# A change to a kernel

A Trainium2 kernel in raw Bass. Each change is traced through the code before it is run; then its result is given, and at the end why.

## The inputs

From the reference program:

~~~python
kernel_name = 'mk_cond_seq_d2_seqx_r4_63f1ce'
~~~

The reference program's inputs, by name, type and shape:

~~~text
x: float32 [64, 64, 256]
cond_256: float32 [64, 64]
L0_cond_attn_gamma_w: float32 [256, 64]
L0_cond_attn_beta_w: float32 [256, 64]
L0_cond_W_q: float32 [256, 256]
L0_cond_W_k: float32 [256, 256]
L0_cond_W_v: float32 [256, 256]
L0_cond_W_o: float32 [256, 256]
L0_cond_attn_alpha_w: float32 [256, 64]
L0_cond_ffn_gamma_w: float32 [256, 64]
L0_cond_ffn_beta_w: float32 [256, 64]
L0_cond_gate_w: float32 [1024, 256]
L0_cond_hidden_w: float32 [1024, 256]
L0_cond_out_w: float32 [256, 1024]
L0_cond_out_b: float32 [256]
L0_cond_ffn_alpha_w: float32 [256, 64]
L1_cond_weight: float32 [256]
L1_cond_bias: float32 [256]
L1_cond_lin_w: float32 [256, 64]
L1_cond_lin_b: float32 [256]
~~~

## The kernel

This version passes the check below. Parts that the changes do not touch are left out, as marked.

~~~python
from contextlib import ExitStack
import numpy as np
import concourse.bass as bass
from concourse import mybir
F32, F32R, BF16, I32 = mybir.dt.float32, mybir.dt.float32r, mybir.dt.bfloat16, mybir.dt.int32
ALU, ACT, AX = mybir.AluOpType, mybir.ActivationFunctionType, mybir.AxisListType
P = 128
B, L, D = 64, 64, 256
HEADS, DH = 16, 16
DT = 64
HID = 4 * D
KD = D // P
SEQ = 8
TOK = SEQ * L
GROUPS = B // SEQ
TT = TOK // P
G = 2
J = 4
CH = HID // P
SCALE = (HEADS / D) ** 0.5
EPS_RMS, EPS_LN = 1e-6, 1e-5
NEWTON = 3
# ... lines 23 to 37 stand in the diff
FIRST_TABLES, OTHER_TABLES = (GA, BA), (GF, BF)
TABLE_BANK = {FIRST_TABLES: 3, OTHER_TABLES: 0}
TABLE_SLOT = {FIRST_TABLES: 0, OTHER_TABLES: 2}
SLOT = {GA: 0, BA: 1, GF: 2, BF: 3}
R_AA, R_AF, R_B, R_SHIFT = range(4)
C_ID, C_PAR, C_PAIR, C_NEG, C_BLK, C_SEL = 0, 128, 130, 132, 134, 166
C_END = C_SEL + G * SEQ * 2
# ... lines 45 to 56 left out
def build(nc, x, xT, condT, tabT, linT, linb, lnw, lnb, wqkT, wvT, woT, ghT, outT, outb_dram,
          consts, out):
    with ExitStack() as ctx:
        def sb(name, shape, dt=F32):
            return ctx.enter_context(nc.sbuf_tensor(name, shape, dt))
        def sem(name):
            return ctx.enter_context(nc.semaphore(name))
# ... lines 64 to 66 left out
        wqk = sb("wqk", [P, 2, KD, 2 * D], F32R)
# ... lines 68 to 71 left out
        tabs = sb("tabs", [P, len(SLOT), KD, B])
# ... lines 73 to 75 left out
        xn = sb("xn", [P, KD, TOK])
        rs_row = sb("rs_row", [P, TOK])
        xs = sb("xs", [P, 2, KD, TOK], F32R)
        qpar = sb("qpar", [P, G, SEQ, 2, L], BF16)
        kpar = sb("kpar", [P, G, SEQ, 2, L])
        qpair = sb("qpair", [P, G, 2, TOK])
        kpair = sb("kpair", [P, G, 2, TOK], BF16)
# ... lines 83 to 102 left out
        mv = sb("mv", [P, TT, 2])
        mean_rs = sb("mean_rs", [P, TT])
        nt1 = sb("nt1", [P, 3, 2, TT])
        nt2 = sb("nt2", [P, 3, TT])
        banks = ctx.enter_context(nc.psum_tensor("banks", [P, 8, 512], F32))
# ... lines 108 to 118 left out
        v_kept, v_swapped = (a[:, :, :].rearrange("p k n -> p (k n)") for a in (xn, work_c))
        max_t = banks[:, 6, :].bitcast(BF16)[:, 0:L]
        ld_tables, ld_lin, ld_x, ld_xt, ld_rs, ld_res, ld_aa, ld_af, ld_b, ld_shift = map(
            sem, ("ld_tables", "ld_lin", "ld_x", "ld_xt", "ld_rs", "ld_res", "ld_aa", "ld_af", "ld_b", "ld_shift"))
        ld_stage = [sem("ld_stage%d" % n) for n in range(9)]
        out_stored, rows_stored, rs_stored = map(sem, ("out_stored", "rows_stored", "rs_stored"))
        zeroed, selectors_ready = sem("zeroed"), sem("selectors_ready")
        tables_mm, rows_mm, tables_ready, identb_ready, setup_dve, setup_act, setup_pool = map(
            sem, ("tables_mm", "rows_mm", "tables_ready", "identb_ready", "setup_dve", "setup_act", "setup_pool"))
        stage_hi, stage_lo = sem("stage_hi"), sem("stage_lo")
        k_mm, q_mm, v_mm, s_mm, mt_mm, st_mm, den_mm, o_mm, xt_mm, op_mm, x2t_mm, gate_mm, hidden_mm, out_mm = map(
            sem, ("k_mm", "q_mm", "v_mm", "s_mm", "mt_mm", "st_mm", "den_mm", "o_mm", "xt_mm", "op_mm", "x2t_mm",
                  "gate_mm", "hidden_mm", "out_mm"))
        x0_steps, x0_hi, x0_lo = map(sem, ("x0_steps", "x0_hi", "x0_lo"))
        qpair_ready, ld_linw = sem("qpair_ready"), sem("ld_linw")
        k_ready, q_ready, v_out, v_moved, v_ready, max_ready, negmax_ready, p_ready = map(
            sem, ("k_ready", "q_ready", "v_out", "v_moved", "v_ready", "max_ready", "negmax_ready", "p_ready"))
        nt1_set, x_stats, norm1_steps, xs_scaled, xn_gamma, xn_scaled, xn_beta, xs_hi, xs_lo = map(
            sem, ("nt1_set", "x_stats", "norm1_steps", "xs_scaled", "xn_gamma", "xn_scaled", "xn_beta", "xs_hi", "xs_lo"))
        o_steps, o_hi, o_lo, x2_steps, x2_stats, norm2_steps, x2n_scaled = map(
            sem, ("o_steps", "o_hi", "o_lo", "x2_steps", "x2_stats", "norm2_steps", "x2n_scaled"))
        x2_gamma, x2_beta, x2s_hi, x2s_lo = map(sem, ("x2_gamma", "x2_beta", "x2s_hi", "x2s_lo"))
        first_beta = sem("first_beta")
        tanh_ready, h_steps, h_hi, h_lo = map(sem, ("tanh_ready", "h_steps", "h_hi", "h_lo"))
        x2_kept, x3_steps, ln_stats, ln_mean, ln_scaled, final_steps = map(
# ... lines 144 to 150 stand in the diff
        W = KD * TOK
        stage = (flat(x2n), flat(x2g)[:, 0:W // 2], flat(x2g)[:, W // 2:W], flat(x2), flat(act_t), flat(x2c),
                 flat(row_af), flat(row_b), flat(x2c))
        def ktiles(a):
            return a.rearrange("(k p) n -> p k n", p=P)
        chunks = [(ktiles(w), parts[:, 0], parts[:, 1]) for w, parts in ((wqkT, wqk), (wvT, wv), (woT, wo))]
        EARLY = len(chunks)
        for k in range(KD):
            for h in range(2):
                cols = slice(HID * h, HID * h + HID)
                chunks.append((ktiles(ghT)[:, k, cols], gh[:, 0, k, cols], gh[:, 1, k, cols]))
        for h in range(2):
            cs = slice(CH // 2 * h, CH // 2 * h + CH // 2)
# ... lines 164 to 167 left out
        def later(g):
            return not isinstance(g, int) or g > 0
        def is_last(g):
            return isinstance(g, int) and g == GROUPS - 1
        def rowed(g):
            return not isinstance(g, int) or g > 1
# ... lines 174 to 177 left out
            return (6, 2, 4)[n % 3]
        def x3_half(h):
            return banks[:, h, :].rearrange("p (t n) -> p t n", t=2)
# ... lines 181 to 195 stand in the diff
            return tabs[:, SLOT[t], :, bass.ds(g * SEQ, SEQ)].unsqueeze(3).to_broadcast([P, KD, SEQ, L])
        def by_seq(ap):
            return ap.rearrange("p k (b t) -> p k b t", b=SEQ)
        def by_token(ap):
            return ap.rearrange("p (b t) -> p b t", b=SEQ)
        x_v = x.rearrange("(g c b) t f -> g (b t) c f", g=GROUPS, c=TT)
        x_run = x.rearrange("(g b) (q r) f -> g (b q) r f", g=GROUPS, r=TT)
        xT_v = xT.rearrange("(k p) (g n) -> g p k n", k=KD, g=GROUPS)
# ... lines 204 to 207 left out
        passes = [(k, a, b) for a, b in ((0, 0), (1, 0), (0, 1)) for k in range(KD)]
        RS = 1 + 3 * NEWTON
        XS, LS = TT + 1, 2 * TT + 1
        N2 = 1 + RS
        X2, X3, FS = 4, 2, 2
        block = ctx.enter_context(nc.Block())
        @block.sync
        def _(sp):
# ... lines 216 to 219 left out
            def load_x(g):
                if not rowed(g):
                    if g:
                        sp.wait_ge(xt_mm, 1)
                    sp.dma_start(xtok[:, :, :], x_v[g]).then_inc(ld_x, 16)
                    return
                if isinstance(g, int):
                    sp.wait_ge(xt_mm, 2)
                sp.wait_ge(x_stats, XS * g)
                sp.dma_start(xtok[:, :, :], x_run[g]).then_inc(ld_x, 16)
            def load_xt(g):
                sp.wait_ge(v_ready, 4 * g)
                sp.dma_start(xn[:, :, :], xT_v[g]).then_inc(ld_xt, 16)
# ... lines 233 to 242 left out
            def load_rows(dst, r, g, done):
                for b in range(2):
                    sp.dma_start(dst[64 * b:64 * b + 64, :, :],
                                 rows_v[r][g][b:b + 1].to_broadcast([L, TT, D])).then_inc(done, 16)
            def load_aa(g):
                load_rows(row_aa, R_AA, g, ld_aa)
            def load_af(f):
                if later(f):
                    sp.wait_ge(x3_steps, X3 * f)
# ... lines 252 to 260 left out
            def move_v(g):
                sp.wait_ge(v_out, 2 * g + 1)
                for e in range(2):
                    sp.dma_start(v_swapped[64 * e:64 * e + 64], v_kept[64 - 64 * e:128 - 64 * e])\
                        .then_inc(v_moved, 16)
# ... lines 266 to 280 left out
            load_stage(4)
            load_stage(5)
# ... lines 283 to 291 stand in the diff
            move_v(1)
            def step(i, first=False):
# ... lines 294 to 338 left out
        def _(pe):
            mm = nc.tensor.matmul
            def warm_up(operand, n, bank=1):
                for _ in range(n):
                    mm(banks[:, bank, :], operand[:, 0:P], operand, start=True, stop=True)
            def setup_tables(names):
                pe.wait_ge(ld_tables, LD_TABLE)
                for i, t in enumerate(names):
                    for k in range(KD):
                        c = (i * KD + k) * B
# ... lines 349 to 355 left out
                mm(banks[0:B, 2, 0:D], cond, linw, start=True, stop=True)
                mm(banks[0:B, 2, D:2 * D], cond, tabw[:, AA, :], start=True, stop=True).then_inc(rows_mm, 1)
# ... lines 358 to 364 stand in the diff
                        pe.wait_ge(xs_scaled, 2)
# ... lines 366 to 384 stand in the diff
                else:
                    pe.wait_ge(stage_hi, 1)
                    pe.wait_ge(x0_hi, 1)
                project_qk(g, 1, 4, k_mm)
            def q_proj(g):
                if rowed(g):
                    pe.wait_ge(k_ready, 4 * g + 4)
                elif not later(g):
                    pe.wait_ge(tables_ready, 3)
                project_qk(g, 0, bank_of_q(g), q_mm)
            def v_proj(g):
                base = bank_of_v(g)
                if not later(g):
                    pe.wait_ge(stage_hi, 2)
                    pe.wait_ge(stage_lo, 2)
                elif not isinstance(g, int) or g > 1:
                    pe.wait_ge(h_steps, 2 * CH * (g - 1))
# ... lines 402 to 407 stand in the diff
                        last = mm(banks[:, base + t // 2, D * (t % 2):D * (t % 2) + D],
# ... lines 409 to 418 stand in the diff
                    if n == 0:
                        pe.wait_ge(q_ready, 2)
                    if n == 1:
                        pe.wait_ge(q_ready, 4)
# ... lines 423 to 425 left out
                elif n == 0:
                    pe.wait_ge(q_ready, 4 * g + 2)
                elif n == 1:
                    pe.wait_ge(q_ready, 4 * g + 4)
# ... lines 430 to 432 left out
                if n == 0:
                    pe.wait_ge(k_ready, 4 * g + 2)
                h, base = n // 2, bank_of_s(g, n)
# ... lines 436 to 442 left out
            def transpose_max(g):
                if not later(g):
                    pe.wait_ge(v_out, 1)
# ... lines 446 to 453 left out
            def add_max(g, n, start):
                h, base = n // 2, bank_of_st(g, n)
# ... lines 456 to 462 left out
            def products(g, n, start):
                h, base = n // 2, bank_of_st(g, n)
# ... lines 465 to 475 left out
            def first_scores(m):
# ... lines 477 to 481 left out
                elif m >= 2:
                    pe.wait_ge(p_ready, m - 1)
                products(0, n, True)
                add_max(0, n, False).then_inc(st_mm, 1)
            def scores(g, h):
                if h == 0:
                    wait_for_scores(g)
                else:
                    fed = 3 if is_last(g) else 5
                    pe.wait_ge(p_ready, 4 * g + 1)
# ... lines 492 to 496 left out
            def attend(g, h):
                pe.wait_ge(p_ready, 4 * g + 2 * h + 2)
# ... lines 499 to 501 left out
                if not h:
                    pe.wait_ge(v_ready, 4 * g + 4)
# ... lines 504 to 507 left out
                for b in range(SEQ):
                    for j in range(J):
                        last = mm(banks[32 * j:32 * j + 32, o_bank, L * b:L * b + L], vblk[:, b, J * h + j],
                                  pt[:, b, j, :], start=True, stop=True)
                last.then_inc(o_mm, 1)
            def first_sums(m):
                h, part = FIRST_ORDER[m]
# ... lines 515 to 520 stand in the diff
                last.then_inc(den_mm if part else den_first, 1)
            def first_values(m):
                h, part = FIRST_ORDER[m]
                if m == 0:
                    pe.wait_ge(v_ready, 4)
                if part:
                    pe.wait_ge(o_steps, h + 1)
                for b in range(4):
                    n = 4 * part + b
                    for j in range(J):
                        last = mm(banks[32 * j:32 * j + 32, FIRST_O[h], L * n:L * n + L], vblk[:, n, J * h + j],
                                  pt[:, 4 * h + b, j, :], start=True, stop=True)
                last.then_inc(o_mm if part else o_first, 1)
            def o_proj(g):
# ... lines 535 to 541 left out
                if not later(g):
                    pe.wait_ge(stage_lo, 3)
                    for half, hi, lo in ((0, o_hi_first, o_lo_first), (1, o_hi, o_lo)):
                        pe.wait_ge(hi, 2)
# ... lines 546 to 552 stand in the diff
                    return
                pe.wait_ge(o_hi, 2 * g + 2)
                tile(0, range(4))
# ... lines 556 to 561 left out
            def transpose_x2(g):
                for t in range(TT):
                    pe.wait_ge(x2n_scaled, TT * g + t + 1)
                    for k in range(KD):
# ... lines 566 to 569 left out
            def gate_hidden(f, c, alternate=False):
                base, back = (2 + 2 * (c % 2), 2) if alternate else (2, 1)
                if c == 0:
                    if not later(f):
                        pe.wait_ge(stage_lo, EARLY + 4)
                    if not alternate:
                        pe.wait_ge(v_out, 2 * f + 2)
                    pe.wait_ge(x2s_hi, KD * f + 1)
# ... lines 578 to 582 left out
                for part, n in steps:
# ... lines 584 to 586 left out
                    if c == 0 and part == 0 and n == 1:
                        pe.wait_ge(x2s_hi, KD * f + KD)
# ... lines 589 to 611 left out
            def gate_hidden_half(g, blocks):
                steps = [(n, part, i) for n in blocks for part in range(2) for i in range(6)]
                if 0 in blocks:
                    pe.wait_ge(x2s_hi, KD * g + KD)
                    steps.sort(key=lambda step: step[2] >= 4)
                for n, part, i in steps:
                    base, half, c = half_base(n), n // CH, n % CH
# ... lines 619 to 623 left out
                    if n == 0 and part == 0 and b:
                        pe.wait_ge(x2s_lo, KD * g + k + 1)
# ... lines 626 to 630 left out
            def ffn_out_half(g, n):
                half, c = n // CH, n % CH
                h = half_slot(hs, n)
                if n == 0:
                    pe.wait_ge(x3_steps, X3 * g)
                pe.wait_ge(h_hi, CH * g + n + 1)
                for a, b in ((0, 0), (1, 0), (0, 1)):
                    if b:
                        pe.wait_ge(h_lo, CH * g + n + 1)
                    for t in range(2):
                        last = mm(banks[:, half, D * t:D * t + D], h[:, b, P * t:P * t + P], wout[:, a, c, :],
# ... lines 642 to 652 stand in the diff
                q_proj(g)
            def first():
                k_proj(0)
                q_proj(0)
                v_proj(0)
                scores_for_max(0, 0)
                scores_for_max(0, 1)
                scores_for_max(0, 2)
# ... lines 661 to 666 stand in the diff
                transpose_max(0)
                first_scores(0)
                first_scores(1)
                first_sums(0)
                first_values(0)
                first_sums(1)
                first_scores(2)
                first_values(1)
# ... lines 675 to 681 stand in the diff
            def main(g):
                f = g - 1
# ... lines 684 to 690 stand in the diff
                scores_for_max(g, 3)
                gate_hidden(f, 2)
                pe.wait_ge(max_ready, 4 * g + 4)
# ... lines 694 to 702 left out
                pe.wait_ge(p_ready, 4 * g + 4)
# ... lines 704 to 766 left out
        def _(act):
            def cut_hi(n):
                act.wait_ge(ld_stage[n], 16)
                nc.scalar.activation(chunks[n][1], stage_view(n), ACT.Copy).then_inc(stage_hi, 1)
            def setup_identity():
                act.wait_ge(ld_tables, LD_TABLE)
                for e in range(2):
                    nc.scalar.activation(identb[64 * e:64 * e + 64, :], ident[64 * e:64 * e + 64, 64 * e:64 * e + 64],
                                         ACT.Copy).then_inc(identb_ready, 1)
            def x0_split():
                for k, done in ((0, x0_hi), (1, xs_hi)):
                    act.wait_ge(x0_steps, 2 * k + 2)
                    nc.scalar.activation(xs[:, 0, k], xn[:, k, :], ACT.Copy).then_inc(done, 1)
            def xs_split(g):
                act.wait_ge(xn_beta, g)
# ... lines 782 to 796 stand in the diff
                act.wait_ge(q_mm, g + 1)
                for h in (1, 0):
                    if h == 0:
                        act.wait_ge(q_ready, 4 * g + 2)
# ... lines 801 to 806 stand in the diff
                base = -(V_EARLY // 2) if rest else bank_of_v(g)
                src = banks[:, base + tiles[0] // 2:base + tiles[-1] // 2 + 1, :].rearrange("p k n -> p (k n)")
                skip = D * (tiles[0] % 2)
                nc.scalar.activation(v_kept[:, D * tiles[0]:D * (tiles[-1] + 1)], src[:, skip:skip + D * len(tiles)],
                                     ACT.Copy).then_inc(v_out, 1)
            def place_v(g, src, same):
                by_tile = vblk[:, :, :, :, :].rearrange("p (t s) j e d -> p t s j e d", s=2)
                v = src.rearrange("p (t j e d) -> p t j e d", t=TT, e=2, d=DH)
                for e in range(2):
                    r = slice(64 * e, 64 * e + 64)
                    nc.scalar.activation(by_tile[r, :, e if same else 1 - e, :, e, :], v[r, :, :, e, :], ACT.Copy)\
                        .then_inc(v_ready, 1)
            def place_v_kept(g):
                act.wait_ge(v_out, 2 * g + 1)
                place_v(g, v_kept, True)
            def place_v_swapped(g):
                act.wait_ge(v_moved, 32 * g + 32)
# ... lines 824 to 830 left out
            def hidden_hi(f, c):
# ... lines 832 to 834 left out
                nc.scalar.activation(hs[:, c % 2, 0, :], act_t[:, c % 2, :], ACT.Copy).then_inc(h_hi, 1)
            def first_exp(m):
                h, part = FIRST_ORDER[m]
                act.wait_ge(st_mm, m + 1)
                if part:
                    act.wait_ge(o_first, h + 1)
                exp_of(bank_of_st(0, 2 * h + part), 4 * h)
# ... lines 842 to 845 left out
            def exp_of(base, b):
                nc.scalar.activation(pt[:, b:b + 4].rearrange("p b (a j) q -> p a b (j q)", a=2),
                                     banks[:, base:base + 2, :].rearrange("p a (b n) -> p a b n", b=4), ACT.Exp,
                                     scale=SCALE).then_inc(p_ready, 1)
            def o_split(g, h):
                act.wait_ge(o_steps, 4 * g + 2 * h + 2)
                nc.scalar.activation(os_[:, 0, h, :], work_c[:, 1, :], ACT.Copy).then_inc(o_hi, 1)
            def first_o_split(m):
                h, part = FIRST_ORDER[m]
# ... lines 855 to 873 stand in the diff
                        act.wait_ge(x2_beta, KD * g + k)
                    else:
                        act.wait_ge((x2_beta, first_beta)[k], 1)
                    nc.scalar.activation(x2s[:, 0, k], x2g[:, k, :], ACT.Copy).then_inc(x2s_hi, 1)
            def scale_x3(f, tiles=range(TT), src=final):
                act.wait_ge(ln_mean, f + 1)
                for t in tiles:
                    nc.scalar.activation(final[:, t, :], src[:, t, :], ACT.Identity,
                                         scale=nt1[:, 1, 1, t:t + 1], bias=mean_rs[:, t:t + 1])\
                        .then_inc(ln_scaled, 1)
            def feed_half(g, n):
# ... lines 885 to 888 left out
                nc.scalar.activation(a, banks[:, half_base(n), 0:HALF], ACT.Tanh, scale=0.5).then_inc(tanh_ready, 1)
                act.wait_ge(h_steps, 2 * CH * g + 2 * n + 2)
                act.wait_ge(out_mm, free)
                nc.scalar.activation(half_slot(hs, n)[:, 0, :], a, ACT.Copy).then_inc(h_hi, 1)
            def feed(f, c, base=2):
                tanh(f, c, base)
# ... lines 895 to 901 stand in the diff
                cut_hi(0)
                cut_hi(1)
                setup_identity()
                x0_split()
                nc.scalar.activation(sel[:, :, :].rearrange("p c (e k) -> p (c e) k", e=2),
                                     cst[:, C_SEL:C_SEL + 2 * G * SEQ].unsqueeze(2).to_broadcast([P, 2 * G * SEQ, L]),
                                     ACT.Copy).then_inc(selectors_ready, 1)
                act.wait_ge(setup_dve, SETUP_TANH)
                nc.scalar.activation(cvec, cvec, ACT.Tanh).then_inc(setup_act, 1)
                cut_hi(2)
                pair_k(0, range(2))
# ... lines 913 to 941 stand in the diff
                if not later(f):
                    cut_hi(8)
# ... lines 944 to 1005 left out
        def _(dve):
# ... lines 1007 to 1068 left out
            def scale_shift_xn(g, k, steps, n):
                o = by_token(banks[:, 4 + k, :])
                dve.wait_ge(xt_mm, g + 1)
                V.tensor_tensor(o, o, table(GA, g, k), ALU.mult).then_inc(steps, 1)
                dve.wait_ge(steps, n + 1)
                return V.tensor_tensor(by_token(xn[:, k, :]), o, table(BA, g, k), ALU.add)
# ... lines 1075 to 1078 left out
            def q_out(g):
                base = bank_of_q(g)
# ... lines 1081 to 1087 left out
            def max_over_keys(g, n):
                dve.wait_ge(s_mm, 4 * g + n + 1)
                base = bank_of_s(g, n)
# ... lines 1091 to 1133 left out
            def cut_hi(n):
                dve.wait_ge(ld_stage[n], 16)
                V.tensor_copy(chunks[n][1], stage_view(n)).then_inc(stage_hi_dve, 1)
# ... lines 1137 to 1194 left out
            def feed_half(g, n):
                a = half_slot(act_t, n)
                base = half_base(n)
# ... lines 1198 to 1218 left out
            def stats_half(g, h):
                tiles = slice(2 * h, 2 * h + 2)
                done = LS * g + 5 * h
# ... lines 1222 to 1225 left out
                dve.wait_ge(ln_stats, done + 4)
                V.tensor_scalar(nt1[:, 0, 1, tiles], mv[:, tiles, 1], EPS_LN, None, ALU.add).then_inc(ln_stats, 1)
# ... lines 1228 to 1234 left out
            def newton_half(g, h, rounds):
                for r in rounds:
                    newton(norm1_steps, RS * (g + 3 + h), r, *root_of(h))
            def finish_half(g):
                x3 = x3_half(1)
                for t in range(2):
                    V.scalar_tensor_tensor(out=x3[:, t, :], in0=x3[:, t, :], scalar=mv[:, 2 + t, 0:1],
                                           in1=w2[:, :], op0=ALU.subtract, op1=ALU.mult).then_inc(last_dve, 1)
                dve.wait_ge(ld_shift, 32 * g + 32)
                dve.wait_ge(out_stored, 16 * g)
                for t in range(2):
                    dve.wait_ge(last_dve, t + 1)
                    V.scalar_tensor_tensor(out=final[:, 2 + t, :], in0=x3[:, t, :],
                                           scalar=nt1[:, 1, 1, 2 + t:3 + t], in1=shift[:, 2 + t, :], op0=ALU.mult,
# ... lines 1249 to 1253 left out
            def first():
# ... lines 1255 to 1258 left out
                dve.wait_ge(x_stats, XS * 2)
                rsqrt_both(1)
                q_out(0)
# ... lines 1262 to 1267 stand in the diff
                    for h in range(2):
                        first_reciprocal(2 * part + h)
# ... lines 1270 to 1280 left out
            def main(g, ln=True):
# ... lines 1282 to 1292 left out
                if ln:
                    dve.wait_ge(x3_steps, X3 * g - X3)
# ... lines 1295 to 1318 left out
            def last(g):
# ... lines 1320 to 1342 left out
                for n in range(1, BLOCKS):
                    feed_half(g, n)
                    if n == 3:
                        dve.wait_ge(x3_steps, X3 * g)
# ... lines 1347 to 1349 left out
                    if n == 5:
                        dve.wait_ge(ln_stats, LS * g)
                        rsqrt_seed(norm1_steps, RS * (g + 2), nt1[:, 0, 1, :], nt1[:, 1, 1, :])
                        newton(norm1_steps, RS * (g + 2), 0, *(nt1[:, i, 1, :] for i in range(3)))
                    if n == 6:
                        for r in range(1, NEWTON):
                            newton(norm1_steps, RS * (g + 2), r, *(nt1[:, i, 1, :] for i in range(3)))
# ... lines 1357 to 1361 left out
                        sums_half(g, 0)
                    if n == 12:
# ... lines 1364 to 1374 stand in the diff
                stats_half(g, 1)
                seed_half(g, 1)
                newton_half(g, 1, range(NEWTON))
                finish_half(g)
            V.memset(nt1[:, :, :, :], 1.0).then_inc(nt1_set, 1)
            dve.wait_ge(nt1_set, 1)
            stats_x(0, xn[:, :, :].rearrange("p k (t n) -> p (k t) n", n=D))
            dve.wait_ge(x_stats, XS)
            rsqrt_both(0)
            for h in range(2):
                tiles = slice(TT // 2 * h, TT // 2 * h + TT // 2)
                V.tensor_tensor(xtok[:, tiles, :], xtok[:, tiles, :],
                                nt1[:, 1, 0, tiles].unsqueeze(2).to_broadcast([P, TT // 2, D]), ALU.mult)\
# ... lines 1388 to 1390 left out
            for k in range(KD):
                scale_shift_xn(0, k, x0_steps, 2 * k).then_inc(x0_steps, 1)
# ... lines 1393 to 1402 left out
        def _(pool):
            tt = nc.gpsimd.tensor_tensor
            def gamma_xn(g):
                pool.wait_ge(ld_xt, 16 * g - 16)
                tt(by_seq(xn[:, :, :]), by_seq(xn[:, :, :]), table(GA, g), ALU.mult).then_inc(xn_gamma, 1)
            def scale_xn(g):
                pool.wait_ge(xn_gamma, g - 1)
                pool.wait_ge(ld_rs, 16 * g - 16)
                tt(xn[:, :, :], xn[:, :, :], rs_row[:, :].unsqueeze(1).to_broadcast([P, KD, TOK]), ALU.mult)\
                    .then_inc(xn_scaled, 1)
            def shift_xn(g):
                pool.wait_ge(xn_scaled, g - 1)
                tt(by_seq(xn[:, :, :]), by_seq(xn[:, :, :]), table(BA, g), ALU.add).then_inc(xn_beta, 1)
            def xs_split(g):
                pool.wait_ge(xs_hi, g + 1)
                tt(xs[:, 1], xn[:, :, :], xs[:, 0].bitcast(F32), ALU.subtract).then_inc(xs_lo, 1)
            def o_split(g, h):
                pool.wait_ge(o_hi, 2 * g + h + 1)
                tt(os_[:, 1, h, :], work_c[:, 1, :], os_[:, 0, h, :].bitcast(F32), ALU.subtract).then_inc(o_lo, 1)
            def first_o_split(m):
                h, part = FIRST_ORDER[m]
                pool.wait_ge(o_hi if part else o_hi_first, h + 1)
# ... lines 1425 to 1436 stand in the diff
                    tt(by_token(x2g[:, k, :]), by_token(x2g[:, k, :]), table(BF, g, k), ALU.add).then_inc(x2_beta, 1)
            def x2_split(g):
                for k in range(KD):
                    pool.wait_ge(x2s_hi, KD * g + k + 1)
                    tt(x2s[:, 1, k], x2g[:, k, :], x2s[:, 0, k].bitcast(F32), ALU.subtract).then_inc(x2s_lo, 1)
            def keep_x2(f):
                if later(f):
                    pool.wait_ge(x3_steps, X3 * f)
# ... lines 1445 to 1448 left out
                tt(x2c[:, :, :], x2[:, :, :], row_b[:, :, :], ALU.add).then_inc(x2_kept, 1)
            def finish_shift():
                pool.wait_ge(setup_act, 1)
                tt(cvec, cvec, lnb_b[0:B], ALU.add).then_inc(setup_pool, 1)
                pool.wait_ge(setup_pool, 1)
                tt(cvec, cvec, lnw_b[0:B], ALU.mult).then_inc(setup_pool, 1)
                pool.wait_ge(setup_pool, 2)
                tt(cvec, cvec, lnb_b[0:B], ALU.add).then_inc(setup_pool, 1)
# ... lines 1457 to 1460 left out
            def shift_x3(f):
                pool.wait_ge(final_steps, FS * f + 1)
                pool.wait_ge(ld_shift, 32 * f + 32)
                tt(final[:, :, :], final[:, :, :], shift[:, :, :], ALU.add).then_inc(final_steps, 1)
# ... lines 1465 to 1469 left out
            def hidden_lo_half(g, n):
                pool.wait_ge(h_hi, CH * g + n + 1)
                h = half_slot(hs, n)
                tt(h[:, 1, :], half_slot(act_t, n), h[:, 0, :].bitcast(F32), ALU.subtract).then_inc(h_lo, 1)
            def keep_half(g, h):
                tiles = slice(2 * h, 2 * h + 2)
                pool.wait_ge(x3_steps, X3 * g)
                pool.wait_ge(ld_b, 32 * g + 32)
                pool.wait_ge(x2_steps, X2 * g + X2)
                tt(x2c[:, tiles, :], x2[:, tiles, :], row_b[:, tiles, :], ALU.add).then_inc(x2_kept, 1)
            def weight_half(f, h):
                tiles = slice(2 * h, 2 * h + 2)
                pool.wait_ge(ln_scaled, TT * f + 2 * h + 2)
                tt(final[:, tiles, :], final[:, tiles, :], w2_half, ALU.mult).then_inc(final_steps, 1)
            def shift_half(f, h):
# ... lines 1485 to 1487 left out
                tt(final[:, tiles, :], final[:, tiles, :], shift[:, tiles, :], ALU.add).then_inc(final_steps, 1)
            def cut_lo(n):
                if n in CUT_ON_DVE:
                    pool.wait_ge(stage_hi_dve, n - CUT_ON_DVE[0] + 1)
                else:
                    pool.wait_ge(stage_hi, n + 1 - (len(CUT_ON_DVE) if n > CUT_ON_DVE[0] else 0))
                tt(chunks[n][2], stage_view(n), chunks[n][1].bitcast(F32), ALU.subtract).then_inc(stage_lo, 1)
            def first():
                nc.gpsimd.memset(vblk[:, :, :, :, :], 0.0).then_inc(zeroed, 1)
                cut_lo(0)
                pool.wait_ge(xs_lo, 1)
                cut_lo(1)
                pool.wait_ge(norm1_steps, RS * 2)
                tt(xtok[:, :, :], xtok[:, :, :], nt1[:, 1, 0, :].unsqueeze(2).to_broadcast([P, TT, D]),
                   ALU.mult).then_inc(xs_scaled, 1)
                cut_lo(2)
                cut_lo(3)
# ... lines 1505 to 1514 stand in the diff
                    cut_lo(7)
                hidden_lo(f, 0)
                if not later(f):
                    cut_lo(8)
                hidden_lo(f, 1)
                if later(f):
# ... lines 1521 to 1523 left out
                if not later(f):
# ... lines 1525 to 1537 left out
                pool.wait_ge(x2n_scaled, TT * (g + 1))
# ... lines 1539 to 1611 left out
~~~

## The check

Each version is built for the chip and then run in the instruction-level simulator with its race detector on. The run must end, and the outputs must be finite and agree with the reference within bounds. A version can fail by a data race, a semaphore race, a deadlock, NaN or inf, wrong values, a read of memory that it has not written, or a refusal by the build. The simulator fills memory that was never written with NaN and refuses most reads of bytes that still belong to an earlier tile. The race detector takes semaphore waits and drains, with what follows from them, as order. Queue order serves between TensorE's matmuls and transposes, except in the row-tile case below; on another engine it does not order a compute instruction's write after an earlier compute instruction's read, whatever the distance. It also counts as data races, when nothing orders them, two engines on one PSUM bank and 32-partition quadrant, reads included; two matmuls from different row tiles of one tiling mode into one bank and quadrant; and two Pool instructions in which different Q7 cores both read or both write the same 16 partitions, the cores being counted from each operand's start partition. A wait on an engine's compute instruction covers its earlier compute instructions. Most reads of SBUF or PSUM bytes last written under another tensor's name are refused, padding included.

## Change 1, to the kernel above

~~~diff
--- before.py
+++ after.py
@@ -23,15 +23,15 @@
 LD_TABLE = 16 * 3
 LD_SHIFT = 16 * 4
 SETUP_TANH, SETUP_ALPHAS, SETUP_SHIFT = 1, 4, 3
-WARM_LOADS, WARM_LAST_MAX, WARM_MAX, WARM_OUTPUT, WARM_NORM = 3, 2, 5, 3, 4
+WARM_LOADS, WARM_LAST_MAX, WARM_MAX, WARM_NORM = 3, 2, 2, 4
 BLOCKS = 2 * CH
 LAG = 3
 V_EARLY = 3
 ZEROED = 1
 HALF = TOK // 2
-FIRST_DEN, FIRST_O, FIRST_PROJ = (7, 0), (6, 1), 2
+FIRST_DEN, FIRST_O, FIRST_PROJ = (7, 4), (6, 5), 0
 FIRST_ORDER = tuple((h, part) for part in range(2) for h in range(2))
-CUT_ON_DVE = (4, 5)
+CUT_ON_DVE = (5,)
 RSQRT_MAGIC = float(0x5F3759DF)
 TABLES = ("attn_gamma", "attn_beta", "attn_alpha", "ffn_gamma", "ffn_beta", "ffn_alpha")
 GA, BA, AA, GF, BF, AF = range(6)
@@ -144,7 +144,7 @@
             sem, ("x2_kept", "x3_steps", "ln_stats", "ln_mean", "ln_scaled", "final_steps"))
         den_first, o_first, recip_first, o_hi_first, o_lo_first = map(
             sem, ("den_first", "o_first", "recip_first", "o_hi_first", "o_lo_first"))
-        stage_hi_dve, xn_first = sem("stage_hi_dve"), sem("xn_first")
+        stage_hi_dve = sem("stage_hi_dve")
         last_dve, last_pool = sem("last_dve"), sem("last_pool")
         def flat(a):
             return a[:, :, :].rearrange("p a n -> p (a n)")
@@ -181,15 +181,19 @@
         def bank_of_s(g, n):
             return 6 - 2 * (n % 2) if later(g) else 2 - 2 * (n % 2)
         def bank_of_st(g, n):
-            return (4, 6, 4, 2)[n] if later(g) else 4 - 2 * (n // 2)
+            return (4, 6, 4, 2)[n] if later(g) else 2 - 2 * (n // 2)
         def quarter(part):
             return slice(HALF * part, HALF * part + HALF)
         def bank_of_proj(g):
             return 6 if later(g) else FIRST_PROJ
         def bank_of_q(g):
-            return 4 if rowed(g) else 0
+            return 4 if later(g) else 0
         def bank_of_v(g):
-            return 2 if later(g) else 6
+            if not later(g):
+                return 6
+            return 2 if rowed(g) else 0
+        def bank_of_k(g):
+            return 4 if rowed(g) or not later(g) else 2
         def table(t, g, m=None):
             if m is not None:
                 return tabs[:, SLOT[t], m, bass.ds(g * SEQ, SEQ)].unsqueeze(2).to_broadcast([P, SEQ, L])
@@ -283,9 +287,9 @@
             load_stage(6)
             sp.wait_ge(setup_dve, SETUP_ALPHAS)
             sp.dma_start(rows_dram[:, 0:R_SHIFT, :], rows[:, 0:R_SHIFT, :]).then_inc(rows_stored, 16)
+            move_v(0)
             sp.wait_ge(rows_stored, 16)
             load_aa(0)
-            move_v(0)
             load_res(0)
             load_stage(7)
             load_stage(8)
@@ -358,7 +362,7 @@
             def transpose_x(g):
                 pe.wait_ge(xs_scaled, 2 * g + 1)
                 if later(g):
-                    pe.wait_ge(p_ready, 3)
+                    pe.wait_ge(k_ready, 4)
                 steps = [(t, k) for t in range(TT) for k in range(KD)]
                 for n, (t, k) in enumerate(steps):
                     if not later(g) and n == len(steps) // 2:
@@ -366,19 +370,20 @@
                     last = nc.tensor.transpose(banks[:, 4 + k, P * t:P * t + P],
                                                xtok[:, t, P * k:P * k + P], ident)
                 last.then_inc(xt_mm, 1)
-            def project_qk(g, which, base, done):
-                for m in range(G):
+            def project_qk(g, which, base, done, ms=range(G)):
+                for m in ms:
                     c = D * which + P * m
                     for n, (k, a, b) in enumerate(passes):
                         if not later(g) and which and m == 0 and n == 1:
                             pe.wait_ge(xs_hi, 1)
                         if not later(g) and which and m == 0 and n == 2:
                             pe.wait_ge(stage_lo, 1)
-                        if b and m == 0:
+                        if b and m == ms[0]:
                             pe.wait_ge(xs_lo, g + 1)
                         last = mm(banks[:, base + m, :], wqk[:, a, k, c:c + P], xs[:, b, k, :],
                                   start=(n == 0), stop=(n == 5))
-                last.then_inc(done, 1)
+                if ms[-1] == G - 1:
+                    last.then_inc(done, 1)
             def k_proj(g):
                 if later(g):
                     pe.wait_ge(xs_hi, g + 1)
@@ -402,6 +407,8 @@
                 else:
                     pe.wait_ge(x2_steps, X2)
                 project_v(base, range(V_EARLY if later(g) else TT))
+                if not rowed(g) and later(g):
+                    project_v(base, range(V_EARLY, TT))
             def project_v(base, tiles):
                 for t in tiles:
                     for n, (k, a, b) in enumerate(passes):
@@ -409,10 +416,7 @@
                                   xs[:, a, k, P * t:P * t + P], wv[:, b, k, :], start=(n == 0), stop=(n == 5))
                 last.then_inc(v_mm, 1)
             def v_rest(g):
-                if rowed(g):
-                    pe.wait_ge(x3_steps, X3 * (g - 1))
-                else:
-                    pe.wait_ge(q_ready, 4 * g + 4)
+                pe.wait_ge(x3_steps, X3 * (g - 1))
                 project_v(-(V_EARLY // 2), range(V_EARLY, TT))
             def scores_for_max(g, n):
                 if not later(g):
@@ -515,6 +519,8 @@
                 pe.wait_ge(p_ready, m + 1)
                 if part:
                     pe.wait_ge(recip_first, h + 1)
+                elif h:
+                    pe.wait_ge(xn_beta, 1)
                 for j in range(J):
                     last = mm(banks[32 * j:32 * j + 32, FIRST_DEN[h], quarter(part)], cst[:, C_BLK:C_BLK + 32],
                               pt[:, 4 * h:4 * h + 4, j, :], start=True, stop=True)
@@ -546,7 +552,8 @@
                         tile(2 * half, range(4))
                         tile(2 * half + 1, range(4))
                         if not half:
-                            warm_up(wqk[:, 0, 0], WARM_OUTPUT, FIRST_PROJ + 1)
+                            pe.wait_ge(xs_hi, 2)
+                            project_qk(1, 1, bank_of_k(1), k_mm, (0,))
                         pe.wait_ge(lo, 2)
                         tile(2 * half, range(4, 6))
                         tile(2 * half + 1, range(4, 6)).then_inc(op_mm, 1)
@@ -642,11 +649,14 @@
                                   start=(c == 0 and a == b and t == 0), stop=(c == CH - 1 and b == 1 and t == 1))
                 last.then_inc(out_mm, 1)
             def head(g):
-                k_proj(g)
+                if rowed(g):
+                    k_proj(g)
+                else:
+                    project_qk(g, 1, bank_of_k(g), k_mm, (1,))
                 v_proj(g)
                 if not rowed(g):
                     pe.wait_ge(x2_stats, TT)
-                    warm_up(wqk[:, 0, 0], WARM_NORM, 0)
+                    warm_up(wqk[:, 0, 0], WARM_NORM, 7)
                 transpose_x2(g - 1)
                 if rowed(g):
                     ffn_out(g - 2, CH - 1)
@@ -661,6 +671,7 @@
                 pe.wait_ge(v_out, 1)
                 warm_up(wqk[:, 0, 0], WARM_LAST_MAX, 7)
                 scores_for_max(0, 3)
+                transpose_x(1)
                 warm_up(wqk[:, 0, 0], WARM_MAX, 7)
                 pe.wait_ge(max_ready, 4)
                 pe.wait_ge(identb_ready, 2)
@@ -675,7 +686,6 @@
                 first_scores(3)
                 first_sums(2)
                 first_values(2)
-                transpose_x(1)
                 first_sums(3)
                 first_values(3)
                 o_proj(0)
@@ -684,7 +694,8 @@
                 gate_hidden(f, 0)
                 scores_for_max(g, 0)
                 scores_for_max(g, 1)
-                v_rest(g)
+                if rowed(g):
+                    v_rest(g)
                 gate_hidden(f, 1)
                 ffn_out(f, 0)
                 scores_for_max(g, 2)
@@ -782,15 +793,16 @@
                 nc.scalar.activation(xs[:, 0], xn[:, :, :], ACT.Copy).then_inc(xs_hi, 1)
             def k_out(g):
                 pair_k(g, range(2))
-                par_k()
+                par_k(g)
             def pair_k(g, js):
                 act.wait_ge(k_mm, g + 1)
                 for j in js:
-                    nc.scalar.activation(kpair[:, :, j, :], banks[:, 4:6, :], ACT.Copy,
+                    nc.scalar.activation(kpair[:, :, j, :], banks[:, bank_of_k(g):bank_of_k(g) + 2, :], ACT.Copy,
                                          scale=cst[:, C_PAIR + j:C_PAIR + j + 1]).then_inc(k_ready, 1)
-            def par_k():
+            def par_k(g):
+                base = bank_of_k(g)
                 for e in range(2):
-                    nc.scalar.activation(kpar[:, :, :, e, :], by_seq(banks[:, 4:6, :]), ACT.Copy,
+                    nc.scalar.activation(kpar[:, :, :, e, :], by_seq(banks[:, base:base + 2, :]), ACT.Copy,
                                          scale=cst[:, C_PAR + e:C_PAR + e + 1]).then_inc(k_ready, 1)
             def pair_q(g):
                 base = bank_of_q(g)
@@ -801,6 +813,10 @@
                     for j in range(2):
                         nc.scalar.activation(qpair[:, h, j, :], banks[:, base + h, :], ACT.Copy,
                                              scale=cst[:, C_PAIR + j:C_PAIR + j + 1]).then_inc(qpair_ready, 1)
+            def keep_v_second():
+                act.wait_ge(v_mm, 3)
+                nc.scalar.activation(v_kept[:, :], banks[:, bank_of_v(1):bank_of_v(1) + 2, :]
+                                     .rearrange("p k n -> p (k n)"), ACT.Copy).then_inc(v_out, 2)
             def keep_v(g, rest=False):
                 act.wait_ge(v_mm, 2 * g + 1 if rest or not later(g) else 2 * g)
                 tiles = range(V_EARLY, TT) if rest else range(V_EARLY if later(g) else TT)
@@ -855,19 +871,6 @@
                 act.wait_ge(o_steps, m + 1)
                 nc.scalar.activation(os_[:, 0, h, quarter(part)], work_c[:, 1, quarter(h)], ACT.Copy)\
                     .then_inc(o_hi if part else o_hi_first, 1)
-            def second_xn(k, seqs):
-                act.wait_ge(xt_mm, 2)
-                for b in seqs:
-                    cols, seq = slice(L * b, L * b + L), SEQ + b
-                    done = xn_beta if k == KD - 1 and b == SEQ - 1 else xn_first
-                    nc.scalar.activation(xn[:, k, cols], banks[:, 4 + k, cols], ACT.Identity,
-                                         scale=tabs[:, SLOT[GA], k, seq:seq + 1],
-                                         bias=tabs[:, SLOT[BA], k, seq:seq + 1]).then_inc(done, 1)
-            def second_split(k):
-                act.wait_ge(xn_first, SEQ if k == 0 else KD * SEQ - 1)
-                if k:
-                    act.wait_ge(xn_beta, 1)
-                nc.scalar.activation(xs[:, 0, k], xn[:, k, :], ACT.Copy).then_inc((x0_hi, xs_hi)[k], 1)
             def x2_split(g):
                 for k in range(KD):
                     if later(g):
@@ -895,7 +898,10 @@
                 hidden_hi(f, c)
             def head(g):
                 k_out(g)
-                keep_v(g)
+                if rowed(g):
+                    keep_v(g)
+                else:
+                    keep_v_second()
                 x2_split(g - 1)
                 pair_q(g)
             def first():
@@ -913,29 +919,25 @@
                 cut_hi(3)
                 pair_q(0)
                 keep_v(0)
-                par_k()
+                par_k(0)
                 act.wait_ge(zeroed, ZEROED)
                 place_v_kept(0)
+                cut_hi(4)
                 place_v_swapped(0)
                 first_exp(0)
                 first_exp(1)
+                xs_split(1)
+                first_exp(2)
                 cut_hi(6)
-                first_exp(2)
                 first_exp(3)
-                first_o_split(0)
-                first_o_split(1)
-                second_xn(0, range(SEQ))
-                second_split(0)
-                second_xn(1, range(2))
-                first_o_split(2)
-                first_o_split(3)
-                second_xn(1, range(2, SEQ))
-                second_split(1)
+                for m in range(4):
+                    first_o_split(m)
                 cut_hi(7)
             def main(g, ln=True):
                 f = g - 1
                 feed(f, 0)
-                keep_v(g, rest=True)
+                if rowed(g):
+                    keep_v(g, rest=True)
                 tanh(f, 1)
                 place_v_kept(g)
                 hidden_hi(f, 1)
@@ -1262,6 +1264,10 @@
                 for n in range(4):
                     max_over_keys(0, n)
                 negate_max(0)
+                dve.wait_ge(v_ready, 2)
+                dve.wait_ge(v_moved, 32)
+                for k in range(KD):
+                    scale_shift_xn(1, k, x0_steps, 4 + 2 * k).then_inc(xn_beta if k else x0_steps, 1)
                 for n in CUT_ON_DVE:
                     cut_hi(n)
                 for part in range(2):
@@ -1364,11 +1370,10 @@
                         stats_half(g, 0)
                         seed_half(g, 0)
                     if n == 13:
-                        newton_half(g, 0, range(2))
-                    if n == 14:
-                        newton_half(g, 0, range(2, NEWTON))
-                        V.scalar_tensor_tensor(out=mean_rs[:, 0:2], in0=mv[:, 0:2, 0], scalar=-1.0,
-                                               in1=nt1[:, 1, 1, 0:2], op0=ALU.mult, op1=ALU.mult).then_inc(ln_mean, 1)
+                        newton_half(g, 0, range(1))
+                newton_half(g, 0, range(1, NEWTON))
+                V.scalar_tensor_tensor(out=mean_rs[:, 0:2], in0=mv[:, 0:2, 0], scalar=-1.0,
+                                       in1=nt1[:, 1, 1, 0:2], op0=ALU.mult, op1=ALU.mult).then_inc(ln_mean, 1)
                 alpha_half(g, 1)
                 add_half(g, 1)
                 sums_half(g, 1)
@@ -1425,12 +1430,6 @@
                 cols = quarter(part)
                 tt(os_[:, 1, h, cols], work_c[:, 1, quarter(h)], os_[:, 0, h, cols].bitcast(F32), ALU.subtract)\
                     .then_inc(o_lo if part else o_lo_first, 1)
-            def second_split():
-                for k in range(KD):
-                    pool.wait_ge((x0_hi, xs_hi)[k], 2)
-                    done = tt(xs[:, 1, k], xn[:, k, :], xs[:, 0, k].bitcast(F32), ALU.subtract)
-                    done.then_inc((x0_lo, xs_lo)[k], 1)
-                pool.wait_ge(x2n_scaled, TT)
             def beta_x2(g):
                 for k in range(KD if later(g) else 1):
                     pool.wait_ge(x2_gamma, KD * g + k + 1)
@@ -1505,10 +1504,10 @@
                 finish_shift()
                 cut_lo(4)
                 cut_lo(5)
+                xs_split(1)
                 cut_lo(6)
                 for m in range(4):
                     first_o_split(m)
-                second_split()
             def main(g, ln=True):
                 f = g - 1
                 if not later(f):
~~~

### Trace

1. The hunks, in order.
 - Constants: `FIRST_DEN` (7,4), `FIRST_O` (6,5), `FIRST_PROJ` 0, `CUT_ON_DVE` (5,), fewer warm-ups.
 - Semaphore `xn_first` is gone.
 - Bank functions: first st banks are 2 and 0, Q(1) is in 4-5, V(1) in 0-1, K(1) in 2-3.
 - SP: `move_v(0)` goes before the `rows_stored` wait.
 - PE: `transpose_x(1)` is earlier and waits `k_ready` 4. `project_qk` takes `ms`. V(1) is done whole in `head`. `first_sums(1)` waits `xn_beta`. Half of K(1) goes inside `o_proj(0)`. The `WARM_NORM` bank becomes 7.
 - ACT: `par_k(g)`, `keep_v_second`, `cut_hi(4)` and `xs_split(1)` are added; `second_xn` and `second_split` are removed.
 - DVE: `scale_shift_xn(1,k)` is added; the Newton rounds in `last` move later.
 - Pool: `xs_split(1)` replaces `second_split`, whose tail waited `x2n_scaled`.

2. Do the stage counts still agree? The ACT order of cuts is 0,1,2,3,4,6,7,8. Pool `cut_lo(4)` waits `stage_hi` 5, which is the cut of 4. `cut_lo(5)` waits `stage_hi_dve` 1. `cut_lo(6)`, (7) and (8) wait 6, 7 and 8. Every value names the right cut. The body of `load_stage` is left out; its printed calls are unchanged.

3. Can `transpose_x(1)` write banks 4-5 early? K(0) was there (`bank_of_k(0)` is 4). Its readers are `pair_k(0, range(2))` and `par_k(0)`, four increments, so `k_ready` 4 covers them all. `xtok` comes through `xs_scaled` 3: two DVE halves and then Pool. Pool needs `norm1_steps` RS*2, which DVE gives before `q_out(0)`. The first scores use banks 2,0,2,0, so nothing else lives in 4-5.

4. Do the DVE counts work? `x0_steps` stands at 4 after group 0. For k=0 it goes to 5, the wait is 5, and the add makes 6. For k=1 it goes to 7, the wait is 7, and the add increments `xn_beta` to 1. The in-place operand is one PSUM input, the table is SBUF and the dtype is fp32, so the two-PSUM-input warning in the Trainium skill's PSUM page does not arise.

5. Does `xn` still hold V(0) when DVE overwrites it? `v_kept` is `xn`. Its readers are `place_v_kept(0)`, two increments of `v_ready`, and the `move_v(0)` DMAs, 32 on `v_moved`. DVE waits exactly `v_ready` 2 and `v_moved` 32. The full DMA count means landed data, as the Trainium skill's DMA page says.

6. Is there a cycle through that wait? SP reaches `move_v(0)` after `setup_dve` 4, so the alphas must be done by DVE earlier. Those lines are left out. The old kernel also required them before any `o_steps`, because `place_v_swapped` needed the same DMA, and the DVE lines between `negate_max` and the reciprocals are printed and hold no alphas. DVE then needs `xt_mm` 2, which PE issues before `transpose_max`. ACT `place_v_kept(0)` needs only `zeroed` and `v_out`. No cycle appears.

7. Are banks 4-5 free for `FIRST_DEN[1]` and `FIRST_O[1]`? `first_sums(1)` has part 0 and h 1, so it takes `elif h` and waits `xn_beta` 1, the last DVE access to 4-5. Bank 5 is written later on the same queue. Later sums and values wait for the reciprocals and `o_steps`.

8. Are the first score banks safe? Order n = 0,2,1,3 gives banks 2,0,2,0. `max_ready` 4 covers the DVE reads of banks 0-3. m=2 waits `p_ready` 1 and m=3 waits `p_ready` 2, the exps that read the same pairs.

9. Is `xs` overwritten too soon? ACT `xs_split(1)` waits `xn_beta` 1 and comes after `keep_v(0)`, which waited `v_mm` 1, so PE has read the old `xs`. `xs_hi` becomes 2. Pool waits 2 and makes `xs_lo` 2. PE waits both before K(1).

10. Does the split K(1) hold? In `o_proj(0)` m=0 writes bank 2, last read by exp 2; PE passed `p_ready` 3 in `first_sums(2)`. `ms[-1]` is 0, so there is no increment. In `head(1)` m=1 writes bank 3 and `k_mm` becomes 2. Projection tiles sit in banks 0-1, whose exp 3 passed `p_ready` 4, so their groups are not cleared by bank 2 traffic. Pool needs cuts 4 and 5 before `xs_split(1)`; neither waits for the projection.

11. V(1): `v_proj(1)` waits `x2_steps` 4, the residual reads of banks 0-1. `v_mm` becomes 2 and then 3; `keep_v_second` waits 3 and adds 2 to `v_out`, giving 3. `move_v(1)` and `place_v_kept(1)` want 3, and `gate_hidden(0,0)` wants 2. Group 2 waits `v_mm` 4, which its early part provides. Writing `v_kept` over `xn` follows the Pool and ACT reads, since V needed `xs_lo` 2.

12. Is an increment by 2 on a compute instruction legal? The Trainium skill overview says compute semaphores go by 1, which leaves a builder risk. The code elsewhere shows compute increments of 1. The semaphore mechanism itself takes a value, and the remote possibility of refusal stays open.

13. Banks 2-3 in `gate_hidden(0,0)`: K(1) is read by ACT in `k_out(1)`, before `keep_v_second` on that queue. A wait on `v_out` covers those earlier reads. The same wait clears V(1) from banks 0-1 before `ffn_out(0,0)`.

14. Q(1) in banks 4-5: the last readers were the DVE reciprocal and `o_steps`, which precede `o_hi` 2, waited in `o_proj(0)`. Then `scores_for_max(1,1)` writes 4-5 while ACT `pair_q` may read them. Groups from 2 on already used this pair for Q; the guard would lie in left-out lines 430-432. The bank 7 warm-up follows the den reads by the same `o_hi` chain.

15. `last(g)`: Newton round 0 is at n=13 and rounds 1-2 are after the loop, so `ln_mean` comes after `feed_half(15)`. The rounds and step numbers remain 0,1,2. ACT's `scale_x3` position in `last` is left out; were it before the tanh of block 15 the engines would block, but nothing printed shows that.

16. Removed Pool wait on `x2n_scaled`: `beta_x2` still waits `x2_gamma`, `x2_split` waits `x2s_hi`, and the cuts wait `stage_hi`. The printed work is ordered without it.

17. No fault follows from the printed lines. The riskiest new access is the DVE write of `xn` over V(0), closed by `dve.wait_ge(v_moved, 32)` with `v_ready` 2. Residual doubts are the position of `ln_mean` against ACT and the increment by 2. The forecast is a pass.

Verdict before the run: it passes the check (chance of passing: 76 in 100).

### Result

The version passed the check. It also gave the right result on a Trainium2 chip.

## Why change 1 passed

A near version failed with a data race:

~~~text
PsumBankConflict: PSUM bank conflict (core 0): Activation READ(banks) and the earlier PE WRITE(banks) both use PSUM bank 1, partitions 0-31, and nothing orders them: the earlier instruction is PE instruction #322 and engine Activation is only synchronized with PE instructions through #316.
Prior Instruction I-637 :  PE Matmult out=[dt.float32@banks_set+768:[[4096, 128], [1, 256]]] in=[dt.float32r@wv_set+768:[[1024, 128], [1, 256]], dt.float32r@xs_set+896:[[2048, 128], [1, 128]]] start_tensor_calc=False stop_tensor_calc=True tile_size=(128, 128) tile_position=(0, 0)  update:S[v_mm]++1
[cut]
~~~

From that version to this one:

~~~diff
--- before.py
+++ after.py
@@ -814,8 +814,12 @@
                         nc.scalar.activation(qpair[:, h, j, :], banks[:, base + h, :], ACT.Copy,
                                              scale=cst[:, C_PAIR + j:C_PAIR + j + 1]).then_inc(qpair_ready, 1)
+            def keep_v_second():
+                act.wait_ge(v_mm, 3)
+                nc.scalar.activation(v_kept[:, :], banks[:, bank_of_v(1):bank_of_v(1) + 2, :]
+                                     .rearrange("p k n -> p (k n)"), ACT.Copy).then_inc(v_out, 2)
             def keep_v(g, rest=False):
                 act.wait_ge(v_mm, 2 * g + 1 if rest or not later(g) else 2 * g)
                 tiles = range(V_EARLY, TT) if rest else range(V_EARLY if later(g) else TT)
-                base = -(V_EARLY // 2) if rest and rowed(g) else bank_of_v(g)
+                base = -(V_EARLY // 2) if rest else bank_of_v(g)
                 src = banks[:, base + tiles[0] // 2:base + tiles[-1] // 2 + 1, :].rearrange("p k n -> p (k n)")
                 skip = D * (tiles[0] % 2)
@@ -895,7 +899,8 @@
             def head(g):
                 k_out(g)
-                keep_v(g)
-                if not rowed(g):
-                    keep_v(g, rest=True)
+                if rowed(g):
+                    keep_v(g)
+                else:
+                    keep_v_second()
                 x2_split(g - 1)
                 pair_q(g)
~~~

The easiest place to break is the read of V(1) out of banks 0-1. In `head`, `v_proj(1)` raises `v_mm` to 2 after tiles 0-2 and to 3 after tile 3. Tiles 2 and 3 share bank 1. The line that keeps it right is `act.wait_ge(v_mm, 3)` in `keep_v_second`, followed by one copy of both banks.

The near version called `keep_v(g)` for g = 1. That waits `v_mm` 2 and reads tiles 0-2, which includes columns 0-255 of bank 1. PE was already free to write tile 3 there. The message names that write: `banks_set+768` is bank 1, column 256, with `update:S[v_mm]++1`, PE instruction #322. Activation is synchronized only through #316, and the six matmuls between are tile 3. The columns are disjoint, but the bank and quadrant are the same. The rule comes from the message and from the Trainium skill's PSUM page, which guards by bank and quadrant and not by address.

The new copy adds 2 to `v_out`, giving 3, the value that `move_v(1)` and `place_v_kept(1)` expect.

The trace in hindsight. The forecast was right. Step 11 decided it: it counts `v_mm` to 2 and then 3, with `keep_v_second` waiting 3, though it does not say that a wait of 2 would collide in bank 1. Step 17 ranks the `xn` overwrite as riskier; step 5 closes that with `v_moved` 32 and `v_ready` 2. One detail is inexact: step 9 says PE waits `xs_hi` 2 and `xs_lo` 2 before K(1), but `project_qk` waits `xs_lo` inside it, at the first pass with `b` set, which is still before `xs[:, 1]` is read.

The result settles step 12: an ACT increment of 2 is accepted and works on the chip, although the skill overview gives 1 for compute. It also settles the doubts of steps 14 and 15, which rested on left-out lines, as did parts of steps 2 and 6.

To carry over. When a PSUM result produced in two signalled parts moves to other banks, check whether the parts now share a bank and quadrant; if they do, make the first reader of that bank wait for the last part written there, or make PE wait for that reader before it writes the later part, even if its columns are disjoint.
